# A change to a kernel

A Trainium2 kernel in Tile. Each change is traced through the code before it is run; then its result is given, and at the end why.

## The reference

~~~python
import numpy as np
import jax
import jax.numpy as jnp
def _softmax(x, axis=-1):
    return jax.nn.softmax(x, axis=axis)
def _gelu(x):
    return jax.nn.gelu(x, approximate=True)
def _silu(x):
    return jax.nn.silu(x)
def _sigmoid(x):
    return jax.nn.sigmoid(x)
def _layernorm(x, axis=-1, eps=1e-5):
    m = jnp.mean(x, axis=axis, keepdims=True)
    v = jnp.var(x, axis=axis, keepdims=True)
    return (x - m) / jnp.sqrt(v + eps)
def _scatter_add(tgt, idx, src, axis=0):
    return tgt.at[idx].add(src)
def _segment_sum(src, seg, n):
    return jax.ops.segment_sum(src, seg, n)
kernel_name = 'mk_adj_preln_d2_adj_512_f85b59'
def setup_inputs(seed: int = 0):
    np.random.seed(seed)
    _w = jnp.asarray
    def _rec_inputs():
        import jax
        import jax.numpy as jnp
        _gk = jax.random.key(seed)
        x = -0.0003929 + 0.9999 * jax.random.normal(jax.random.fold_in(_gk, 1), (128, 128, 512), jnp.float32)
        _w = (1.0 + jnp.arange(128, dtype=jnp.float32)) ** -0.5
        _w = _w / _w.mean()
        _pij = jnp.clip(0.0625 * _w[:, None] * _w[None, :], 0.0, 1.0)
        _a = jax.random.uniform(jax.random.fold_in(_gk, 2), (128, 128)) < _pij
        _a = jnp.logical_or(_a, jnp.swapaxes(_a, -1, -2))
        _a = jnp.logical_or(_a, jnp.eye(128, dtype=bool))
        _af = _a.astype(jnp.float32)
        _af = _af * jax.random.uniform(jax.random.fold_in(_gk, 3), (128, 128), jnp.float32, 0.05, 1)
        adj = _af
        return x, adj
    x, adj = _rec_inputs()
    def _L0_gnn_setup():
        import jax, jax.numpy as jnp
        import numpy as np
        B, N, F_IN, F_OUT = (16, 2048, 512, 512)
        key = jax.random.key(seed)
        k1, k2, k3 = jax.random.split(key, 3)
        x = jax.random.normal(k1, (B, N, F_IN), dtype=jnp.float32)
        adj = jax.random.uniform(k2, (N, N), dtype=jnp.float32)
        bound = np.sqrt(6.0 / F_OUT)
        weight = jax.random.uniform(k3, (F_IN, F_OUT), dtype=jnp.float32, minval=-bound, maxval=bound)
        bias = jnp.zeros((F_OUT,), dtype=jnp.float32)
        return {'x': x, 'adj': adj, 'weight': weight, 'bias': bias}
    _L0_gnn_all = _L0_gnn_setup()
    _L0_gnn_in = {k: v for k, v in _L0_gnn_all.items() if k in ('weight', 'bias', )}
    del _L0_gnn_all
    def _L1_gnn_setup():
        import jax, jax.numpy as jnp
        import numpy as np
        B, N, D, H = (4, 2048, 512, 8)
        HD = D // H
        key = jax.random.key(seed)
        ks = jax.random.split(key, 10)
        x = jax.random.normal(ks[0], (B, N, D), dtype=jnp.float32)
        adj = (jax.random.uniform(ks[1], (N, N)) < 0.1).astype(jnp.float32)
        s = 1.0 / np.sqrt(D)
        Wq = jax.random.normal(ks[2], (D, D), dtype=jnp.float32) * s
        Wk = jax.random.normal(ks[3], (D, D), dtype=jnp.float32) * s
        Wv = jax.random.normal(ks[4], (D, D), dtype=jnp.float32) * s
        Wo = jax.random.normal(ks[5], (D, D), dtype=jnp.float32) * s
        bq = jnp.zeros((D,), jnp.float32)
        bk = jnp.zeros((D,), jnp.float32)
        bv = jnp.zeros((D,), jnp.float32)
        bo = jnp.zeros((D,), jnp.float32)
        return {'x': x, 'adj': adj, 'Wq': Wq, 'bq': bq, 'Wk': Wk, 'bk': bk, 'Wv': Wv, 'bv': bv, 'Wo': Wo, 'bo': bo}
    _L1_gnn_all = _L1_gnn_setup()
    _L1_gnn_in = {k: v for k, v in _L1_gnn_all.items() if k in ('Wq', 'bq', 'Wk', 'bk', 'Wv', 'bv', 'Wo', 'bo', )}
    del _L1_gnn_all
    return {
        "x": x,
        "adj": adj,
        "L0_gnn_weight": _L0_gnn_in["weight"],
        "L0_gnn_bias": _L0_gnn_in["bias"],
        "L1_gnn_Wq": _L1_gnn_in["Wq"],
        "L1_gnn_bq": _L1_gnn_in["bq"],
        "L1_gnn_Wk": _L1_gnn_in["Wk"],
        "L1_gnn_bk": _L1_gnn_in["bk"],
        "L1_gnn_Wv": _L1_gnn_in["Wv"],
        "L1_gnn_bv": _L1_gnn_in["bv"],
        "L1_gnn_Wo": _L1_gnn_in["Wo"],
        "L1_gnn_bo": _L1_gnn_in["bo"],
    }
def reference(x, adj, L0_gnn_weight, L0_gnn_bias, L1_gnn_Wq, L1_gnn_bq, L1_gnn_Wk, L1_gnn_bk, L1_gnn_Wv, L1_gnn_bv, L1_gnn_Wo, L1_gnn_bo):
    import jax
    import jax.numpy as jnp
    def _L0_gnn_ref(x, adj, weight, bias):
        import jax, jax.numpy as jnp
        import numpy as np
        B, N, F_IN, F_OUT = (16, 2048, 512, 512)
        deg = adj.sum(axis=1)
        deg_inv_sqrt = jnp.where(deg > 0, jax.lax.rsqrt(deg), 0.0)
        norm_adj = adj * deg_inv_sqrt[:, None] * deg_inv_sqrt[None, :]
        support = jnp.einsum('bni,io->bno', x, weight)
        output = jnp.einsum('nm,bmo->bno', norm_adj, support)
        return output + bias
    def _L1_gnn_ref(x, adj, Wq, bq, Wk, bk, Wv, bv, Wo, bo):
        import jax, jax.numpy as jnp
        import numpy as np
        B, N, D, H = (4, 2048, 512, 8)
        HD = D // H
        b, n, d = x.shape
        q = (x @ Wq + bq).reshape(b, n, H, HD)
        k = (x @ Wk + bk).reshape(b, n, H, HD)
        v = (x @ Wv + bv).reshape(b, n, H, HD)
        scores = jnp.einsum('bqhd,bkhd->bhqk', q, k) / jnp.sqrt(jnp.float32(HD))
        scores = scores + (1.0 - adj)[None, None, :, :] * -1000000000.0
        attn = jax.nn.softmax(scores, axis=-1)
        out = jnp.einsum('bhqk,bkhd->bqhd', attn, v).reshape(b, n, d)
        return out @ Wo + bo
    h = jnp.maximum(_layernorm(x, axis=-1), 0.0)
    x = x + _L0_gnn_ref(h, adj, L0_gnn_weight, L0_gnn_bias)
    h = jnp.maximum(_layernorm(x, axis=-1), 0.0)
    x = x + _L1_gnn_ref(h, adj, L1_gnn_Wq, L1_gnn_bq, L1_gnn_Wk, L1_gnn_bk, L1_gnn_Wv, L1_gnn_bv, L1_gnn_Wo, L1_gnn_bo)
    return x
~~~

## The kernel

This version passes the check below.

~~~python
from contextlib import ExitStack
import concourse.bass as bass
import concourse.tile as tile
from concourse import mybir
from concourse.masks import make_identity
from concourse._compat import with_exitstack
F32 = mybir.dt.float32
U16 = mybir.dt.uint16
AF = mybir.ActivationFunctionType
ALU = mybir.AluOpType
AX = mybir.AxisListType
EPS = 1e-5
NEG = 1e9
A11, A12, S1, A22, S2, S3, S4 = range(7)
W11, T1, W21, T2, W22, T3, T4 = range(7)
P1, P5, P2, P6, P3, P7, P4 = PRODUCTS = (
    (A11, W11),
    (S1, T1),
    (A12, W21),
    (S2, T2),
    (S4, W22),
    (S3, T3),
    (A22, T4),
)
LEFT_AT = {A11: 0, A12: 4, S1: 11, A22: 18, S2: 25, S3: 29, S4: 33}
RIGHT_AT = {W11: 0, T1: 4, W21: 11, T2: 18, W22: 22, T3: 29, T4: 33}
SLOTS = 40
WINOGRAD_LEFT = ((4, 0, 1, True), (1, 1, 3, False), (5, 1, 0, True), (6, 2, 5, True))
WINOGRAD_RIGHT = ((4, 3, 1, True), (1, 1, 0, True), (5, 3, 1, True), (6, 2, 5, True))
PHASES = (((0, 0, 0), (3, 6, 1), (2, 2, 2), (1, 1, 3)), ((6, 3, 3), (5, 5, 0)), ((4, 4, 0),))
FIRST_LEFT = ((4, 0, 3, False), (5, 2, 3, True), (6, 1, 0, True), (2, 0, 2, False), (1, 1, 3, False))
FIRST_RIGHT = ((4, 0, 3, False), (5, 1, 3, True), (6, 2, 0, True), (1, 0, 1, False), (2, 2, 3, False))
SEVEN = ((3, 6, 0, 0), (0, 5, 0, 1), (2, 3, 0, 2), (1, 0, 0, 3), (4, 4, 1, 0), (5, 2, 1, 1), (6, 1, 1, 2))
def twice(t, at, n):
    return t[:, at[0] + n : at[1] + n + 1 : at[1] - at[0], :]
def combine_one(engine, t, at, step):
    out, x, y, minus = step
    engine.tensor_tensor(twice(t, at, out), twice(t, at, x), twice(t, at, y), ALU.subtract if minus else ALU.add)
def combine_within(engine, t, at, steps):
    for step in steps:
        combine_one(engine, t, at, step)
@with_exitstack
def kernel_body(
    ctx: ExitStack,
    tc: tile.TileContext,
    x: bass.AP,
    adj: bass.AP,
    w0: bass.AP,
    b0: bass.AP,
    wq: bass.AP,
    bq: bass.AP,
    wk: bass.AP,
    bk: bass.AP,
    wv: bass.AP,
    bv: bass.AP,
    wo: bass.AP,
    bo: bass.AP,
    out: bass.AP,
):
    nc = tc.nc
    B, N, D = x.shape
    P = 128
    H = 8
    HD = D // H
    NC = D // P
    GB = 4
    NG = B // GB
    SCALE = HD ** -0.5
    const = ctx.enter_context(tc.tile_pool(name="const", bufs=1))
    wp = ctx.enter_context(tc.tile_pool(name="wp", bufs=1))
    dp = ctx.enter_context(tc.tile_pool(name="dp", bufs=1, space=bass.MemoryType.DRAM))
    xp = ctx.enter_context(tc.tile_pool(name="xp", bufs=8))
    hp = ctx.enter_context(tc.tile_pool(name="hp", bufs=2))
    op = ctx.enter_context(tc.tile_pool(name="op", bufs=1))
    qp = ctx.enter_context(tc.tile_pool(name="qp", bufs=1))
    ap = ctx.enter_context(tc.tile_pool(name="ap", bufs=1))
    sp = ctx.enter_context(tc.tile_pool(name="sp", bufs=6))
    ps_c = ctx.enter_context(tc.tile_pool(name="ps_c", bufs=1, space=bass.MemoryType.PSUM))
    ps_t = ctx.enter_context(tc.tile_pool(name="ps_t", bufs=2, space=bass.MemoryType.PSUM))
    def small_bank(name):
        return ps_t.tile([P, 512], F32, tag="bank", name=name)
    bank = {k: ps_c.tile([P, 512], F32, tag=f"bank_{k}", name=f"bank_{k}") for k in ("a0", "a1", "d0", "d1", "b", "c")}
    turn = [0]
    att_buf = [ap.tile([P, H, P], F32, tag=f"att{b}", name=f"att{b}") for b in range(GB)]
    planes = ap.tile([P, H * P], F32, tag="planes", name="planes")
    planes_dram = [dp.tile([P, 2, H * P], U16, tag=f"planes_{b}", name=f"planes_{b}") for b in range(GB)]
    adj_sb, an = (att_buf[2][:, i, :] for i in range(2))
    bias_part, ones = planes[:, 0:D], planes[:, D : D + P]
    nc.sync.dma_start(adj_sb, adj)
    xts = {}
    def load_x(g, halves=(0, 1)):
        for half in halves:
            t = xts[g, half] = xp.tile([P, 2, D], F32, tag="xt", name=f"xt_{g}_{half}")
            b = g * GB + 2 * half
            nc.sync.dma_start(t, x[b : b + 2].rearrange("b n f -> n b f"))
    w_sb, w_dram = {}, {}
    w_buf = [wp.tile([P, SLOTS, P], F32, tag=f"w{i}", name=f"w{i}") for i in range(3)]
    class Weight:
        def __init__(self, t):
            self.t = t
        def blocks(self, k):
            return self.t[:, RIGHT_AT[k] : RIGHT_AT[k] + 4, :].rearrange("p (c r) f -> p c (r f)", c=2)
        def slot(self, k, n):
            return self.t[:, RIGHT_AT[k] + n, :]
    def blocks_in_dram(w):
        return w.rearrange("(k c p) (o f) -> k o p c f", p=P, c=2, f=256)
    def load_w(name, w, t):
        w_sb[name] = Weight(t)
        for k, row, column in ((W11, 0, 0), (W21, 1, 0), (T1, 0, 1), (W22, 1, 1)):
            nc.sync.dma_start(w_sb[name].blocks(k), blocks_in_dram(w)[row, column])
    def keep_w(name):
        w_dram[name] = dp.tile([P, SLOTS, P], F32, tag=f"w_{name}", name=f"wd_{name}")
        nc.sync.dma_start(w_dram[name], w_sb[name].t)
    reloads = []
    def next_buffer():
        reloads.append(None)
        return w_buf[(len(reloads) - 1) % 3]
    def reload_w(name):
        w_sb[name] = Weight(next_buffer())
        nc.sync.dma_start(w_sb[name].t, w_dram[name])
    def load_b(name, b):
        t = const.tile([P, D], F32, name=f"b_{name}")
        nc.sync.dma_start(t, b.partition_broadcast(P))
        return t
    xts[0, 0] = xp.tile([P, 2, D], F32, tag="xt", name="xt_0_0")
    for b in range(2):
        nc.sync.dma_start(xts[0, 0][:, b, :], x[b])
    load_w("0", w0, w_buf[0])
    load_x(0, (1,))
    b0_bc = load_b("0", b0)
    load_x(1)
    load_w("q", wq, w_buf[1])
    bqk = const.tile([P, 2, NC], F32, name="bqk")
    with nc.allow_non_contiguous_dma(reason="two bias vectors, once"):
        nc.sync.dma_start(bqk[:, 0, :], bq.rearrange("(c p) -> p c", p=P))
        nc.sync.dma_start(bqk[:, 1, :], bk.rearrange("(c p) -> p c", p=P))
    load_w("k", wk, w_buf[2])
    bo_bc = load_b("o", bo)
    bv_c = const.tile([P, NC], F32, name="bv_c")
    with nc.allow_non_contiguous_dma(reason="one bias vector, once"):
        nc.sync.dma_start(bv_c, bv.rearrange("(c p) -> p c", p=P))
    load_x(2)
    ident = const.tile([P, P], F32, name="ident")
    mhalf = const.tile([P, 2], F32, name="mhalf")
    ant = const.tile([P, N], F32, name="ant")
    msk = const.tile([P, N], F32, name="msk")
    warm = const.tile([P, 1], F32, name="warm")
    def constants():
        nc.vector.memset(mhalf, -0.5)
        nc.vector.memset(ones, 1.0)
        nc.scalar.activation(warm, mhalf[:, 0:1], AF.Exp)
        make_identity(nc, ident)
        deg = const.tile([P, 1], F32, name="deg")
        nc.vector.tensor_reduce(deg, adj_sb, AX.X, ALU.add)
        degc = const.tile([P, 1], F32, name="degc")
        nc.vector.tensor_scalar(degc, deg, 1.1754944e-38, None, ALU.max)
        dis = const.tile([P, 1], F32, name="dis")
        nc.gpsimd.tensor_tensor(dis, degc, mhalf[:, 0:1], ALU.pow)
        pos = const.tile([P, 1], F32, name="pos")
        nc.vector.tensor_scalar(pos, deg, 0.0, None, ALU.is_gt)
        nc.vector.tensor_scalar(msk, adj_sb, 1.0, NEG, ALU.subtract, ALU.mult)
        ln1(0, 0, (0,))
        ln1(0, 0, (1,))
        disz = const.tile([P, 1], F32, name="disz")
        nc.vector.tensor_tensor(disz, dis, pos, ALU.mult)
        nc.vector.tensor_scalar(an, adj_sb, disz, None, ALU.mult)
        gcn_norm(0, 0)
        gcn_norm(0, 1)
        spin(9)
        pt_an = small_bank("pt_an")
        nc.tensor.transpose(pt_an[:, :N], an, ident)
        nc.vector.tensor_scalar(ant, pt_an[:, :N], disz, None, ALU.mult)
    def combine_w(name, engine, steps=(0, 1, 2, 3)):
        t = w_sb[name].blocks
        for k in steps:
            out, x, y, f = (
                (T3, W22, T1, ALU.subtract),
                (T2, T3, W11, ALU.add),
                (T4, W21, T2, ALU.subtract),
                (T1, T1, W11, ALU.subtract),
            )[k]
            engine.tensor_tensor(t(out), t(x), t(y), f)
    INNER = [((T1, W22), step) for step in FIRST_RIGHT[:3]]
    INNER += [((W21, T4), WINOGRAD_RIGHT[0])]
    INNER += [((T1, W22), step) for step in FIRST_RIGHT[3:]]
    INNER += [((W21, T4), step) for step in WINOGRAD_RIGHT[1:]]
    def combine_inner(name, engine, steps=range(9)):
        for k in steps:
            pair, step = INNER[k]
            combine_one(engine, w_sb[name].t, tuple(RIGHT_AT[b] for b in pair), step)
    wo_rows = []
    def load_wo():
        for y in range(2):
            t = xp.tile([P, 2, D], F32, tag="xt", name=f"wo_{y}")
            nc.sync.dma_start(t, wo[y * 256 : (y + 1) * 256].rearrange("(c p) f -> p c f", p=P))
            wo_rows.extend((t[:, 0], t[:, 1]))
    def output_bias_part(c):
        part = bias_part
        if c == 0:
            nc.vector.tensor_scalar(part, wo_rows[0], bv_c[:, 0:1], None, ALU.mult)
        else:
            nc.vector.scalar_tensor_tensor(part, wo_rows[c], bv_c[:, c : c + 1], part, ALU.mult, ALU.add)
    def output_bias():
        pb = small_bank("pb")
        nc.tensor.matmul(pb, ones, bias_part, start=True, stop=True)
        nc.vector.tensor_tensor(bo_bc, pb, bo_bc, ALU.add)
    third = att_buf[3][:, 0:NC].rearrange("p c f -> p (c f)")
    class Norm:
        def __init__(self, src, name):
            self.src = src
            self.st = sp.tile([P, 2, 6], F32, tag="st", name=f"st_{name}")
            self.mv = sp.tile([P, 2, 2], F32, tag="mv", name=f"mv_{name}")
            self.ve = sp.tile([P, 2], F32, tag="ve", name=f"ve_{name}")
            self.rs = sp.tile([P, 2], F32, tag="rs", name=f"rs_{name}")
            self.nb = sp.tile([P, 2], F32, tag="nb", name=f"nb_{name}")
        def scale(self, js):
            c = slice(js[0], js[-1] + 1)
            for j in js:
                nc.vector.bn_stats(self.st[:, j, :], self.src[:, j, :])
                nc.vector.bn_aggr(self.mv[:, j, :], self.st[:, j, :])
            nc.vector.tensor_scalar(self.ve[:, c], self.mv[:, c, 1], EPS, None, ALU.add)
            nc.gpsimd.tensor_tensor(self.rs[:, c], self.ve[:, c], mhalf[:, c], ALU.pow)
            for j in js:
                nc.gpsimd.tensor_scalar(
                    self.nb[:, j : j + 1], self.mv[:, j, 0:1], self.rs[:, j : j + 1], -1.0, ALU.mult, ALU.mult
                )
    def normalised(src, j, norm, name, start=False):
        rs, nb = norm.rs, norm.nb
        if start:
            h = third
        else:
            h = hp.tile([P, D], F32, tag="h", name=name)
        nc.scalar.activation(h, src[:, j, :], AF.Relu, bias=nb[:, j : j + 1], scale=rs[:, j : j + 1])
        return h
    def add_bias(t, bias):
        nc.gpsimd.tensor_tensor(t, t, bias.unsqueeze(1).to_broadcast([P, t.shape[1], D]), ALU.add)
    class Operands:
        def __init__(self, name):
            self.t = op.tile([P, SLOTS, P], F32, tag=name, name=name)
        def blocks(self, i):
            return self.t[:, LEFT_AT[i] : LEFT_AT[i] + 4, :].rearrange("p (c j) n -> p c j n", c=2)
        def slot(self, i, n):
            return self.t[:, LEFT_AT[i] + n, :]
        def blocks_of(self, b):
            half, j = divmod(b, 2)
            x, y = ((A11, A12), (S1, A22))[half]
            step = LEFT_AT[y] - LEFT_AT[x]
            t = self.t[:, LEFT_AT[x] : LEFT_AT[x] + 2 * step, :].rearrange("p (y s) n -> p y s n", y=2)
            return t[:, :, j : j + 3 : 2, :]
        def combine(self, engine, inner=True, then=None, within=None):
            t, then, within = self.blocks, then or engine, within or engine
            engine.tensor_tensor(t(S3), t(A11), t(S1), ALU.subtract)
            engine.tensor_tensor(t(S1), t(S1), t(A22), ALU.add)
            then.tensor_tensor(t(S2), t(S1), t(A11), ALU.subtract)
            then.tensor_tensor(t(S4), t(A12), t(S2), ALU.subtract)
            if inner:
                combine_within(within, self.t, (LEFT_AT[S1], LEFT_AT[S4]), FIRST_LEFT)
                combine_within(within, self.t, (LEFT_AT[A12], LEFT_AT[A22]), WINOGRAD_LEFT)
    op_mix, op_norm, op_att = (Operands(f"op_{k}") for k in "aho")
    tail = []
    class Projection:
        def __init__(self, a, w, region, weights_stay, first=None, inner=True, whole=None):
            self.a, self.w, self.region, self.stay, self.first = a, w, region, weights_stay, first
            self.inner, self.whole = inner, whole if inner else None
        def matmul(self, out, left, right, start):
            lhsT, rhs = (right, left) if self.stay else (left, right)
            nc.tensor.matmul(out, lhsT, rhs, start=start, stop=True, skip_group_check=True)
        def product(self, out, product, fresh):
            i, k = product
            out = out.rearrange("p (r f) -> p r f", r=2)
            left, right = self.left.blocks(i), self.right.blocks(k)
            for c in range(2):
                for r in range(2):
                    start = fresh and c == 0 and r == 0
                    if self.stay:
                        self.matmul(out[:, r], left[:, c], right[:, c, r * P : (r + 1) * P], start)
                    else:
                        self.matmul(out[:, r], left[:, c, r, :], right[:, c, :], start)
        def seven(self, product, fresh):
            i, k = product
            for x, y, b, place in SEVEN:
                self.matmul(
                    bank[f"d{b}"][:, place * P : (place + 1) * P],
                    self.left.slot(i, x),
                    self.right.slot(k, y),
                    fresh and place == 0,
                )
        def phase(self, out, product, n):
            i, k = product
            for m, (x, y, place) in enumerate(PHASES[n]):
                self.matmul(
                    out[:, place * P : (place + 1) * P],
                    self.left.slot(i, x),
                    self.right.slot(k, y),
                    n == 0 and m == 0,
                )
        def cut(self, half, y):
            t = self.region(half, y)
            return t.rearrange("p r (j f) -> p j r f" if self.stay else "p j (r f) -> p j r f", f=P)
        def add(self, dst, src, f=ALU.add):
            nc.vector.tensor_tensor(dst, dst, src, f)
        @staticmethod
        def diagonal(dst):
            d0, d1 = dst[:, 0, 0, :], dst[:, 1, 1, :]
            return bass.AP(d0.tensor, d0.offset, [d0.ap[0], [d1.offset - d0.offset, 2], d0.ap[-1]])
        def read(self, half, y, src):
            t = self.region(half, y)
            nc.vector.tensor_tensor(t, src.rearrange("p (r f) -> p r f", r=2), t, ALU.add)
        def read_first(self, half, y, src):
            if self.first is None:
                self.read(half, y, src)
            else:
                self.first(self.region(half, y), src.rearrange("p (r f) -> p r f", r=2), y)
        def read_seven(self, half, y, part, first=False):
            dst = self.cut(half, y)
            diagonal = self.diagonal(dst)
            m = [bank[f"d{b}"].rearrange("p (s f) -> p s f", f=P) for b in range(2)]
            columns = m[0][:, 0:2].unsqueeze(2).to_broadcast([P, 2, 2, P])
            if part == 1:
                self.add(dst[:, 1, 0], m[0][:, 3])
                self.add(diagonal, m[1][:, 1:3])
                self.add(dst[:, 0, 1], m[0][:, 2])
                self.add(diagonal, m[0][:, 2:4], ALU.subtract)
                return
            if first and self.first is not None:
                self.first(dst.rearrange("p j r f -> p r j f"), columns, y)
            else:
                self.add(dst.rearrange("p j r f -> p r j f"), columns)
            self.add(diagonal, m[1][:, 0:1].to_broadcast([P, 2, P]))
        def read_phase(self, half, y, src, n):
            dst, m = self.cut(half, y), src.rearrange("p (s f) -> p s f", f=P)
            if n == 0:
                self.add(dst[:, :, 0], m[:, 0:2])
                self.add(self.diagonal(dst), m[:, 2:4])
            elif n == 1:
                self.add(dst[:, 0, 1], m[:, 3])
                self.add(dst[:, 0, 1], m[:, 0])
            else:
                self.add(dst[:, 1], m[:, 0:1].to_broadcast([P, 2, P]))
        def step(self, n):
            a, inner = bank[f"a{turn[0]}"], self.inner
            t, m = self.region(1, 0), bank["c"]
            left = tail.pop(0) if n in (1, 2) and tail else None
            if left:
                left[0]()
            if n == 0:
                self.left, self.right = self.a(), w_sb[self.w]
                self.product(a, P1, True)
                self.read_first(0, 0, a)
            elif n == 1:
                if inner:
                    self.seven(P5, True)
                else:
                    self.product(bank["d0"], P5, True)
            elif n == 2:
                if inner:
                    self.phase(bank["b"], P2, 0)
                else:
                    self.product(bank["b"], P2, True)
            elif n == 3:
                self.product(a, P6, False)
                self.read_first(0, 1, a)
            elif n == 4:
                if inner:
                    self.phase(bank["b"], P2, 1)
                    self.seven(P3, False)
                    self.read_phase(0, 0, bank["b"], 1)
                else:
                    self.product(bank["d0"], P3, False)
            elif n == 5 and self.whole:
                self.phase(m, P4, 0)
                self.product(a, P7, False)
                self.whole(t[:, 0, :], m[:, : 2 * P], 0)
                self.whole(t[:, 1, P:], m[:, 3 * P :], 1)
                self.add(t[:, 0, :P], m[:, 2 * P : 3 * P])
                self.add(t[:, 0, :], a[:, : 2 * P])
                self.add(t[:, 1, P:], a[:, 3 * P :])
                turn[0] = 1 - turn[0]
            elif n == 5:
                self.product(a, P7, False)
                reads = [lambda: self.read_first(1, 0, a), lambda: self.read(1, 1, a)]
                for f in reads if self.stay else reads[::-1]:
                    f()
                turn[0] = 1 - turn[0]
            elif self.whole:
                self.phase(m, P4, 1)
                self.phase(bank["b"], P2, 2)
                self.whole(t[:, 1, :P], m[:, 3 * P :], 1)
                self.add(t[:, 1, :P], m[:, :P])
                self.read_phase(0, 0, bank["b"], 2)
                a = bank[f"a{1 - turn[0]}"]
                self.add(t[:, 1, :P], a[:, 2 * P : 3 * P])
                self.read(1, 1, a)
            elif inner:
                self.phase(bank["b"], P2, 2)
                self.phase(bank["c"], P4, 0)
                self.read_phase(0, 0, bank["b"], 2)
                self.read_phase(1, 0, bank["c"], 0)
                for k in (1, 2):
                    tail.append(
                        (
                            lambda k=k: self.phase(bank["c"], P4, k),
                            lambda k=k: self.read_phase(1, 0, bank["c"], k),
                        )
                    )
            else:
                self.product(bank["c"], P4, True)
                self.read(1, 0, bank["c"])
            if left:
                left[1]()
            if n == 2:
                if inner:
                    self.read_phase(0, 0, bank["b"], 0)
                else:
                    self.read(0, 0, bank["b"])
        def rest(self, n):
            inner = self.inner
            if n == 1:
                if inner:
                    self.read_seven(1, 1, 0, True)
                else:
                    self.read_first(1, 1, bank["d0"])
            elif n == 2 and inner:
                self.read_seven(1, 1, 1)
            elif n == 4:
                if inner:
                    self.read_seven(0, 1, 0)
                    self.read_seven(0, 1, 1)
                else:
                    self.read(0, 1, bank["d0"])
        def last(self):
            self.phase(bank["c"], P4, 2)
            self.read_phase(1, 0, bank["c"], 2)
        def steps(self):
            steps = [[lambda n=n: self.step(n), lambda n=n: self.rest(n)] for n in range(7)]
            if self.whole:
                steps[6].append(self.last)
            return steps
    scale1, op_a, op_h, op_o = {}, {}, {}, {}
    hs = {}
    def ln1(g, half, js=(0, 1)):
        if (g, half) not in scale1:
            scale1[g, half] = Norm(xts[g, half], f"1_{g}_{half}")
        scale1[g, half].scale(js)
    def gcn_norm(g, b):
        half, j = divmod(b, 2)
        hs[g, b] = normalised(xts[g, half], j, scale1[g, half], f"h_{g}_{b}", g == 1 and b == 2)
    def gcn_mix(g, b):
        if b == 0:
            op_a[g] = op_att if g == 1 else op_mix
        h = hs.pop((g, b))
        pa = small_bank(f"pa_{g}_{b}")
        for c in range(NC):
            nc.tensor.matmul(pa[:, c * P : (c + 1) * P], h[:, c * P : (c + 1) * P], ant, start=True, stop=True)
        src = pa.rearrange("p (y c n) -> p y c n", y=2, c=2)
        if g == 1 and b < 2:
            nc.vector.tensor_copy(op_a[g].blocks_of(b), src)
        else:
            nc.scalar.copy(op_a[g].blocks_of(b), src)
    def gcn_operands(g):
        op_a[g].combine(nc.vector if g < 3 else nc.gpsimd, g > 1, within=nc.gpsimd)
    def gcn_residual(g, half, js=(0, 1)):
        add_bias(xts[g, half][:, js[0] : js[-1] + 1, :], b0_bc)
    def residual_projection(g, a, w, inner):
        def region(half, y):
            return xts[g, half][:, :, y * 256 : (y + 1) * 256]
        return Projection(a, w, region, False, None, inner).steps()
    def gcn_weight(g):
        return residual_projection(g, lambda: op_a[g], "0", g > 1)
    def gcn_weight_plain(b):
        half, j = divmod(b, 2)
        w = w_sb["0"].blocks
        out = bank[("d0", "d1", "b", "c")[b]]
        for y, rows in enumerate(((w(W11), w(W21)), (w(T1), w(W22)))):
            for c in range(NC):
                block = ((A11, A12), (S1, A22))[half][c // 2]
                nc.tensor.matmul(
                    out[:, y * 256 : (y + 1) * 256],
                    op_a[0].slot(block, 2 * (c % 2) + j),
                    rows[c // 2][:, c % 2, :],
                    start=(c == 0),
                    stop=(c == NC - 1),
                )
        t = xts[0, half][:, j, :]
        nc.vector.tensor_tensor(t, out, t, ALU.add)
    def spin(n):
        for _ in range(n):
            nc.tensor.matmul(bank["a1"][:, :P], ones, ones, start=True, stop=True)
    scale2 = {}
    def ln2(g, half, js=(0, 1)):
        if (g, half) not in scale2:
            scale2[g, half] = Norm(xts[g, half], f"2_{g}_{half}")
        scale2[g, half].scale(js)
    def norm_h(g, b):
        half, j = divmod(b, 2)
        hs[g, b] = normalised(xts[g, half], j, scale2[g, half], f"h2_{g}_{b}", g == 0 and b == 2)
    def transpose_h(g, b):
        if b == 0:
            op_h[g] = op_norm
        h2 = hs.pop((g, b))
        pt = small_bank(f"pt_{g}_{b}")
        for c in range(NC):
            nc.tensor.transpose(pt[:, c * P : (c + 1) * P], h2[:, c * P : (c + 1) * P], ident)
        nc.scalar.copy(op_h[g].blocks_of(b), pt.rearrange("p (y c n) -> p y c n", y=2, c=2))
    def attention_operands(g):
        op_h[g].combine(nc.vector if g < 2 else nc.gpsimd, g > 0, within=nc.gpsimd)
    def attention_residual(g, half):
        add_bias(xts[g, half], bo_bc)
    qs, ks, vs = {}, {}, {}
    def qk(g, i):
        nm, store = (("q", qs), ("k", ks))[i]
        def region(half, y):
            if g not in store:
                store[g] = qp.tile([P, NC, GB * P], F32, tag=nm, name=f"{nm}_{g}")
            return store[g][:, 2 * y : 2 * y + 2, half * 256 : (half + 1) * 256]
        def first(dst, src, y):
            for r in range(2):
                oc = 2 * y + r
                nc.scalar.activation(dst[:, r], src[:, r], AF.Identity, bias=bqk[:, i, oc : oc + 1], scale=1.0)
        def part(dst, src, r):
            nc.scalar.activation(dst, src, AF.Identity, bias=bqk[:, i, r : r + 1], scale=1.0)
        return Projection(lambda: op_h[g], nm, region, True, first, g > 0, part if i == 1 else None).steps()
    def values(g):
        def region(half, y):
            if g not in vs:
                vs[g] = qp.tile([P, GB, D], F32, tag="v", name=f"v_{g}")
            return vs[g][:, 2 * half : 2 * half + 2, y * 256 : (y + 1) * 256]
        def first(dst, src, y):
            nc.scalar.copy(dst, src)
        return Projection(lambda: op_h[g], "v", region, False, first, g > 0).steps()
    maxima, sums = {}, {}
    def scores(g, b):
        cols = slice(b * P, (b + 1) * P)
        if b == 3:
            pair = [small_bank(f"pss_{g}_{b}_{p}") for p in range(2)]
        else:
            pair = [bank[k] for k in (("b", f"a{1 - turn[0]}") if b == 1 else ("d0", "d1"))]
        pss = [t.rearrange("q (c k) -> q c k", c=NC) for t in pair]
        for c in range(NC):
            for p in range(2):
                rows = slice(p * HD, (p + 1) * HD)
                nc.tensor.matmul(pss[p][:, c, :], qs[g][rows, c, cols], ks[g][rows, c, cols], start=True, stop=True)
        for p in range(2):
            dst = att_buf[b][:, p * NC : (p + 1) * NC, :]
            if masked_apart(g, b):
                nc.scalar.activation(dst, pss[p], AF.Copy, scale=SCALE)
            else:
                mask = msk.unsqueeze(1).to_broadcast([P, NC, P])
                nc.vector.scalar_tensor_tensor(dst, pss[p], SCALE, mask, ALU.mult, ALU.add)
    def masked_apart(g, b):
        return b == 3 and g < NG - 1
    def add_mask(g, b):
        att = att_buf[b]
        nc.gpsimd.tensor_tensor(att, att, msk.unsqueeze(1).to_broadcast([P, H, P]), ALU.add)
    def row_max(g, b):
        nmx = maxima[g, b] = sp.tile([P, H], F32, tag="nmx", name=f"nmx_{g}_{b}")
        nc.vector.tensor_reduce(nmx, att_buf[b], AX.X, ALU.max, negate=True)
    def exponentials(g, b, first, last):
        att, nmx = att_buf[b], maxima[g, b]
        if first == 0:
            sums[g, b] = sp.tile([P, H], F32, tag="sm", name=f"sm_{g}_{b}")
        sm = sums[g, b]
        for h in range(first, last):
            nc.scalar.activation(
                att[:, h, :], att[:, h, :], AF.Exp, bias=nmx[:, h : h + 1], scale=1.0, accum_out=sm[:, h : h + 1]
            )
    def softmax_end(g, b):
        att = att_buf[b]
        rsm = sp.tile([P, H], F32, tag="rsm", name=f"rsm_{g}_{b}")
        nc.vector.reciprocal(rsm, sums.pop((g, b)))
        nc.gpsimd.tensor_tensor(att, att, rsm.unsqueeze(2).to_broadcast([P, H, P]), ALU.mult)
    def split_att(g, b):
        halves = att_buf[b].bitcast(U16).rearrange("q h (k z) -> q z (h k)", z=2)
        two = planes.bitcast(U16).rearrange("q (z j) -> q z j", z=2)
        nc.scalar.copy(two, halves)
        nc.sync.dma_start(planes_dram[b], two)
    def turn_att(g, b):
        nc.sync.dma_start_transpose(out=att_buf[b].bitcast(U16), in_=planes_dram[b].rearrange("q z j -> (q z) j"))
    def transpose_att(g, b):
        att = att_buf[b]
        for p in range(2):
            pt = small_bank(f"paT_{g}_{b}_{p}")
            for c in range(NC):
                nc.tensor.transpose(pt[:, c * P : (c + 1) * P], att[:, p * NC + c, :], ident)
            dst = att[:, p * NC : (p + 1) * NC, :].rearrange("k c q -> k (c q)")
            nc.scalar.copy(dst, pt)
    def attend(g, b):
        if b == 0:
            op_o[g] = op_mix if g == NG - 1 else op_att
        aT = att_buf[b]
        if b == 2 or b == 3:
            po = small_bank(f"po_{g}_{b}")
        else:
            po = bank["b" if b == 0 else f"a{1 - turn[0]}"]
        for c in range(NC):
            for p in range(2):
                h = 2 * c + p
                nc.tensor.matmul(
                    po[p * HD : (p + 1) * HD, c * P : (c + 1) * P],
                    vs[g][:, b, h * HD : (h + 1) * HD],
                    aT[:, p * NC + c, :],
                    start=True,
                    stop=True,
                )
        nc.scalar.copy(op_o[g].blocks_of(b), po.rearrange("p (y c n) -> p y c n", y=2, c=2))
    def output_operands(g):
        op_o[g].combine(nc.vector if g == NG - 1 else nc.gpsimd, g < NG - 1, nc.gpsimd)
    def attention_out(g):
        inner = g < NG - 1
        return residual_projection(g, lambda: op_o[g], "o" if inner else "o last", inner)
    def store_half(g, half, cols=slice(0, D)):
        b = g * GB + 2 * half
        nc.sync.dma_start(out[b : b + 2].rearrange("b n f -> n b f")[:, :, cols], xts[g, half][:, :, cols])
    plan = {}
    def at(slot, place, f, *args):
        plan.setdefault((slot, place), []).append((f, *args))
    for t in range(-1, NG + 1):
        last = t == NG - 1
        if 0 <= t - 1 < NG - 1:
            g = t - 1
            if last:
                at(t, "Q0b", row_max, g, 2)
                at(t, "Q2", exponentials, g, 2, 0, H // 2)
                at(t, "Q3", exponentials, g, 2, H // 2, H)
                at(t, "Q3b", softmax_end, g, 2)
                at(t, "K0b", row_max, g, 3)
                at(t, "K2", exponentials, g, 3, 0, H // 2)
                at(t, "K3", exponentials, g, 3, H // 2, H)
                at(t, "K3", transpose_att, g, 2)
                at(t, "K4", softmax_end, g, 3)
                at(t, "K6b", transpose_att, g, 3)
            else:
                at(t, "W2b", row_max, g, 2)
                at(t, "W4", exponentials, g, 2, 0, H // 2)
                at(t, "W5", exponentials, g, 2, H // 2, H)
                at(t, "W6", softmax_end, g, 2)
                at(t, "Q1b", split_att, g, 2)
                at(t, "Q4", turn_att, g, 2)
                at(t, "Q0b", row_max, g, 3)
                at(t, "Q2", exponentials, g, 3, 0, H // 2)
                at(t, "Q3", exponentials, g, 3, H // 2, H)
                at(t, "Q4", softmax_end, g, 3)
                at(t, "Q6b", split_att, g, 3)
                at(t, "K2", turn_att, g, 3)
            for b in range(GB):
                at(t, "V0", attend, g, b)
        if t == 0:
            at(0, "Q0b", ln2, 1, 0)
            at(0, "Q1b", ln2, 1, 1)
            at(0, "K6", norm_h, 1, 0)
            at(0, "K6", norm_h, 1, 1)
            at(1, "W0", transpose_h, 1, 0)
            at(1, "W0", norm_h, 1, 2)
            at(1, "W1", transpose_h, 1, 1)
            at(1, "W1", norm_h, 1, 3)
            at(1, "W2", transpose_h, 1, 2)
            at(1, "W3", transpose_h, 1, 3)
            at(1, "W3", attention_operands, 1)
            at(2, "W6", attention_residual, 1, 0)
            at(2, "W6", attention_residual, 1, 1)
        elif 1 <= t + 1 < NG and t >= 0:
            g = t + 1
            at(t, "V0", ln2, g, 0)
            at(t, "V0", ln2, g, 1)
            at(t, "V5b", norm_h, g, 0)
            at(t, "V6", norm_h, g, 1)
            at(t, "Y1", transpose_h, g, 0)
            at(t, "Y1", norm_h, g, 2)
            at(t, "Y2", transpose_h, g, 1)
            at(t, "Y2", norm_h, g, 3)
            at(t, "Y3", transpose_h, g, 2)
            at(t, "Y4", transpose_h, g, 3)
            at(t, "Y5", attention_operands, g)
            at(t + 1, "W6", attention_residual, g, 0)
            at(t + 1, "W6", attention_residual, g, 1)
        if 1 < t <= NG:
            at(t, "Y3" if t == NG else "Q3" if last else "W3", store_half, t - 2, 1)
        if 3 <= t + 2 < NG:
            at(t, "W0", load_x, t + 2, (0,))
            at(t, "W4" if t > 1 else "W0", load_x, t + 2, (1,))
        if 2 <= t + 2 < NG:
            g = t + 2
            at(t, "Q3b", ln1, g, 0)
            at(t, "Q6b", ln1, g, 1)
            places = (("Q6b", "K1"), ("K0b", "K2"), ("K1b", "K3"), ("K2b", "K5"))
            for b, (norm, mix) in enumerate(places):
                at(t, norm, gcn_norm, g, b)
                at(t, mix, gcn_mix, g, b)
            at(t, "K5" if t > 0 else "V1b", gcn_operands, g)
            at(t, "Y1" if t > 0 else "K3", gcn_residual, g, 0)
            at(t, "Y2" if t > 0 else "K3", gcn_residual, g, 1)
        if 0 <= t < NG:
            g = t
            for b in (0, 1, 3, 2):
                at(t, "V0", scores, g, b)
            if t > 0:
                at(t, "V0", output_operands, t - 1)
            at(t, "V3b", row_max, g, 0)
            at(t, "V3b", exponentials, g, 0, 0, H // 2)
            at(t, "V4b", exponentials, g, 0, H // 2, H)
            at(t, "V6", softmax_end, g, 0)
            if last:
                at(t, "V5b", row_max, g, 1)
                at(t, "V5b", exponentials, g, 1, 0, H // 2)
                at(t, "V6", exponentials, g, 1, H // 2, H)
                at(t, "Y1b", softmax_end, g, 1)
                at(t, "Y2", transpose_att, g, 0)
                at(t, "Y4", transpose_att, g, 1)
            else:
                if t > 0:
                    at(t, "Y3b", row_max, g, 1)
                    at(t, "Y4", exponentials, g, 1, 0, H // 2)
                    at(t, "Y5b", exponentials, g, 1, H // 2, H)
                    at(t + 1, "W0", softmax_end, g, 1)
                    if t + 1 == NG - 1:
                        at(t + 1, "K0", transpose_att, g, 1)
                else:
                    at(t, "V4b", row_max, g, 1)
                    at(t, "V5b", exponentials, g, 1, 0, H // 2)
                    at(t, "V6", exponentials, g, 1, H // 2, H)
                    at(t + 1, "W1b", softmax_end, g, 1)
                at(t, "Y2b", split_att, g, 0)
                at(t, "Y6", turn_att, g, 0)
                if t + 1 < NG - 1:
                    at(t + 1, "W3b", split_att, g, 1)
                    at(t + 1, "Q0", turn_att, g, 1)
                at(*((t, "Y4") if t > 0 else (1, "W6")), add_mask, g, 3)
        if last:
            g = t
            at(t, "Y0", row_max, g, 2)
            at(t + 1, "W0", combine_w, "o last", nc.gpsimd)
            at(t, "Y1", exponentials, g, 2, 0, H)
            at(t, "Y1b", row_max, g, 3)
            at(t, "Y2b", softmax_end, g, 2)
            at(t, "Y3", exponentials, g, 3, 0, H)
            at(t, "Y4b", softmax_end, g, 3)
            at(t, "Y6", transpose_att, g, 2)
            at(t + 1, "W0", transpose_att, g, 3)
            for b in range(GB):
                at(t + 1, "W0", attend, g, b)
            at(t + 1, "W0", output_operands, g)
            at(t + 1, "Y4", store_half, g, 0, slice(0, 256))
            at(t + 1, "Y5", store_half, g, 0, slice(256, 512))
            at(t + 1, "Y6", store_half, g, 1, slice(256, 512))
    uses = ["v", "o"]
    for t in range(2, NG + 1):
        uses += ["0"] if t + 1 < NG else []
        uses += ["q", "k", "v"] if t < NG else []
        uses += ["o" if t < NG else "o last"]
    uses = iter(uses)
    def prefetch():
        for name in uses:
            if name == "o last":
                load_w(name, wo, next_buffer())
            else:
                reload_w(name)
            return
    def block(t, kind, g, dense_of):
        dense = dense_of(g) if 0 <= g < NG else None
        for n in range(7):
            for place, part in ((f"{kind}{n}", 0), (f"{kind}{n}b", 1), (f"{kind}{n}c", 2)):
                for f, *args in plan.get((t, place), ()):
                    f(*args)
                if dense is not None and part < len(dense[n]):
                    if n == 3 and part == 0 and t > 0 and (t, kind) != (1, "W"):
                        prefetch()
                    dense[n][part]()
    def prologue():
        constants()
        spin(5)
        gcn_mix(0, 0)
        gcn_mix(0, 1)
        ln1(0, 1)
        combine_w("0", nc.vector, (0, 1, 2))
        gcn_residual(0, 0, (0,))
        gcn_norm(0, 2)
        gcn_weight_plain(0)
        gcn_residual(0, 0, (1,))
        gcn_mix(0, 2)
        gcn_norm(0, 3)
        ln1(1, 0)
        ln1(1, 1)
        gcn_weight_plain(1)
        gcn_residual(0, 1)
        gcn_mix(0, 3)
        gcn_norm(1, 0)
        gcn_norm(1, 1)
        gcn_weight_plain(2)
        gcn_mix(1, 0)
        gcn_norm(1, 2)
        gcn_mix(1, 1)
        gcn_norm(1, 3)
        for b in (2, 3):
            gcn_mix(1, b)
        for half in range(2):
            gcn_residual(1, half)
        ln2(0, 0)
        gcn_operands(1)
        gcn_weight_plain(3)
        combine_w("0", nc.vector, (3,))
        ln2(0, 1)
        for n, product in enumerate(gcn_weight(1)):
            if n == 1:
                norm_h(0, 0)
                norm_h(0, 1)
            elif n == 2:
                transpose_h(0, 0)
                norm_h(0, 2)
            elif n == 3:
                transpose_h(0, 1)
                norm_h(0, 3)
                combine_w("q", nc.gpsimd)
            elif n == 4:
                transpose_h(0, 2)
            elif n == 5:
                transpose_h(0, 3)
                attention_operands(0)
            product[0]()
            product[1]()
        load_w("v", wv, op_att.t)
        load_wo()
        for n in range(4):
            at(0, f"Q{n}b", combine_w, "k", nc.vector, (n,))
            at(0, f"K{n}b", combine_w, "v", nc.vector, (n,))
            at(0, f"K{n + 2}", output_bias_part, n)
        at(0, "Q0", combine_inner, "0", nc.gpsimd)
        at(0, "Q2", keep_w, "0")
        at(0, "K0", combine_inner, "q", nc.gpsimd)
        at(0, "K2", keep_w, "q")
        at(1, "W0", combine_inner, "v", nc.gpsimd)
        at(1, "W2", keep_w, "v")
        at(1, "W3", load_w, "o", wo, op_att.t)
        at(0, "V0", combine_inner, "k", nc.gpsimd)
        at(0, "V2", keep_w, "k")
        at(1, "Q3b", combine_w, "o", nc.gpsimd)
        at(1, "K0", combine_inner, "o", nc.gpsimd)
        at(1, "K0", keep_w, "o")
        at(0, "V1", output_bias)
        at(1, "K1", attention_residual, 0, 0)
        at(1, "K5", attention_residual, 0, 1)
    with tc.manual_schedule(
        engines={
            mybir.EngineType.PE,
            mybir.EngineType.DVE,
            mybir.EngineType.Activation,
            mybir.EngineType.Pool,
            mybir.EngineType.SP,
        }
    ):
        prologue()
        for t in range(NG + 1):
            if t > 0:
                block(t, "W", t + 1, gcn_weight)
            if t < NG:
                block(t, "Q", t, lambda g: qk(g, 0))
                block(t, "K", t, lambda g: qk(g, 1))
                block(t, "V", t, values)
            block(t, "Y", t - 1, attention_out)
            if 0 < t < NG:
                store_half(t - 1, 0)
            elif t == NG:
                store_half(t - 1, 1, slice(0, 256))
_INS = [
    "x",
    "adj",
    "L0_gnn_weight",
    "L0_gnn_bias",
    "L1_gnn_Wq",
    "L1_gnn_bq",
    "L1_gnn_Wk",
    "L1_gnn_bk",
    "L1_gnn_Wv",
    "L1_gnn_bv",
    "L1_gnn_Wo",
    "L1_gnn_bo",
]
_OUTS = [((128, 128, 512), "float32")]
def kernel(**inputs):
    import numpy as _np
    import concourse.bacc as _bacc
    import concourse.tile as _tile
    from concourse import mybir as _mybir
    from concourse.bass_utils import run_bass_kernel_spmd as _run
    nc = _bacc.Bacc("TRN2", target_bir_lowering=False, num_devices=1)
    arrays, args = {}, []
    for name in _INS:
        a = _np.ascontiguousarray(inputs[name])
        arrays[f"in_{name}_dram"] = a
        args.append(nc.dram_tensor(f"in_{name}_dram", a.shape, _mybir.dt.from_np(a.dtype), kind="ExternalInput").ap())
    for i, (shape, dtype) in enumerate(_OUTS):
        dt = _mybir.dt.from_np(_np.dtype(dtype))
        args.append(nc.dram_tensor(f"out_{i}_dram", shape, dt, kind="ExternalOutput").ap())
    with _tile.TileContext(nc) as tc:
        kernel_body(tc, *args)
    r = _run(nc, [arrays], core_ids=[0])
    got = tuple(r.results[0][f"out_{i}_dram"] for i in range(len(_OUTS)))
    return got[0]
~~~

## The check

Each version is built for the chip and then run in the instruction-level simulator with its race detector on. The run must end, and the outputs must be finite and agree with the reference within bounds. A version can fail by a data race, a semaphore race, a deadlock, NaN or inf, wrong values, a read of memory that it has not written, or a refusal by the build. The simulator fills memory that was never written with NaN and refuses most reads of bytes that still belong to an earlier tile. Tile gives a tile its slot at its first write; tiles of one tag take their slots in the order in which the code first writes them, while other ready work may be reordered; a deadlock over slots is found when the kernel is built.

## Change 1, to the kernel above

~~~diff
--- before.py
+++ after.py
@@ -618,30 +618,20 @@
         last = t == NG - 1
         if 0 <= t - 1 < NG - 1:
             g = t - 1
-            if last:
-                at(t, "Q0b", row_max, g, 2)
-                at(t, "Q2", exponentials, g, 2, 0, H // 2)
-                at(t, "Q3", exponentials, g, 2, H // 2, H)
-                at(t, "Q3b", softmax_end, g, 2)
-                at(t, "K0b", row_max, g, 3)
-                at(t, "K2", exponentials, g, 3, 0, H // 2)
-                at(t, "K3", exponentials, g, 3, H // 2, H)
-                at(t, "K3", transpose_att, g, 2)
-                at(t, "K4", softmax_end, g, 3)
-                at(t, "K6b", transpose_att, g, 3)
-            else:
-                at(t, "W2b", row_max, g, 2)
-                at(t, "W4", exponentials, g, 2, 0, H // 2)
-                at(t, "W5", exponentials, g, 2, H // 2, H)
-                at(t, "W6", softmax_end, g, 2)
-                at(t, "Q1b", split_att, g, 2)
-                at(t, "Q4", turn_att, g, 2)
-                at(t, "Q0b", row_max, g, 3)
-                at(t, "Q2", exponentials, g, 3, 0, H // 2)
-                at(t, "Q3", exponentials, g, 3, H // 2, H)
-                at(t, "Q4", softmax_end, g, 3)
-                at(t, "Q6b", split_att, g, 3)
-                at(t, "K2", turn_att, g, 3)
+            at(t, "W0b", row_max, g, 2)
+            at(t, "W1b", split_att, g, 1)
+            at(t, "W2", exponentials, g, 2, 0, H // 2)
+            at(t, "W3", exponentials, g, 2, H // 2, H)
+            at(t, "W4b", row_max, g, 3)
+            at(t, "W4b", softmax_end, g, 2)
+            at(t, "W5", exponentials, g, 3, 0, H // 2)
+            at(t, "W5", turn_att, g, 1)
+            at(t, "W6", exponentials, g, 3, H // 2, H)
+            at(t, "Q0b", softmax_end, g, 3)
+            at(t, "Q1b", split_att, g, 2)
+            at(t, "Q4", split_att, g, 3)
+            at(t, "Q5", turn_att, g, 2)
+            at(t, "K0", turn_att, g, 3)
             for b in range(GB):
                 at(t, "V0", attend, g, b)
         if t == 0:
@@ -680,13 +670,13 @@
             at(t, "W4" if t > 1 else "W0", load_x, t + 2, (1,))
         if 2 <= t + 2 < NG:
             g = t + 2
-            at(t, "Q3b", ln1, g, 0)
-            at(t, "Q6b", ln1, g, 1)
-            places = (("Q6b", "K1"), ("K0b", "K2"), ("K1b", "K3"), ("K2b", "K5"))
+            at(t, "Q0b", ln1, g, 0)
+            at(t, "Q2b", ln1, g, 1)
+            places = (("Q1b", "Q3"), ("Q2", "Q4"), ("Q4b", "Q6"), ("Q5", "K1"))
             for b, (norm, mix) in enumerate(places):
                 at(t, norm, gcn_norm, g, b)
                 at(t, mix, gcn_mix, g, b)
-            at(t, "K5" if t > 0 else "V1b", gcn_operands, g)
+            at(t, "K1" if t > 0 else "V1b", gcn_operands, g)
             at(t, "Y1" if t > 0 else "K3", gcn_residual, g, 0)
             at(t, "Y2" if t > 0 else "K3", gcn_residual, g, 1)
         if 0 <= t < NG:
@@ -708,22 +698,17 @@
                 at(t, "Y4", transpose_att, g, 1)
             else:
                 if t > 0:
-                    at(t, "Y3b", row_max, g, 1)
-                    at(t, "Y4", exponentials, g, 1, 0, H // 2)
-                    at(t, "Y5b", exponentials, g, 1, H // 2, H)
-                    at(t + 1, "W0", softmax_end, g, 1)
-                    if t + 1 == NG - 1:
-                        at(t + 1, "K0", transpose_att, g, 1)
+                    at(t, "V6b", row_max, g, 1)
+                    at(t, "Y1", exponentials, g, 1, 0, H // 2)
+                    at(t, "Y2", exponentials, g, 1, H // 2, H)
+                    at(t, "Y4", softmax_end, g, 1)
                 else:
                     at(t, "V4b", row_max, g, 1)
                     at(t, "V5b", exponentials, g, 1, 0, H // 2)
                     at(t, "V6", exponentials, g, 1, H // 2, H)
                     at(t + 1, "W1b", softmax_end, g, 1)
-                at(t, "Y2b", split_att, g, 0)
+                at(t, "Y3b", split_att, g, 0)
                 at(t, "Y6", turn_att, g, 0)
-                if t + 1 < NG - 1:
-                    at(t + 1, "W3b", split_att, g, 1)
-                    at(t + 1, "Q0", turn_att, g, 1)
                 at(*((t, "Y4") if t > 0 else (1, "W6")), add_mask, g, 3)
         if last:
             g = t
~~~

### Trace

1. The diff, in order.
- Hunk 1 (`0 <= t - 1 < NG - 1`): the `if last` split goes. Every slot t now runs, for g = t-1: `row_max`, `exponentials`, `softmax_end`, `split_att`, `turn_att` on att_buf[1], [2], [3], mostly in block W. Touches `planes`, planes_dram[1..3], tags nmx, sm, rsm.
- Hunk 2: `ln1`, `gcn_norm`, `gcn_mix`, `gcn_operands` of g = t+2 move earlier. Touches tag h (2 slots), Norm tags (6), PSUM tag bank (2), op_mix.
- Hunk 3: for t > 0, softmax of (t,1) moves to V6b..Y4; `split_att(g,0)` moves from Y2b to Y3b; the old split, turn and transpose of b = 1 go, replaced in hunk 1.

2. Do the places of hunk 1 run in every slot? NG = 128/4 = 32. Block W runs for t = 1..32 and walks the plan even where `dense` is None (t = 31 gives g = 32). So t = 31 executes its W places too.

3. att_buf[1], first trip t = 1, g = 0. Iteration t = 0 registers `at(t + 1, "W1b", softmax_end, g, 1)`; iteration t = 1 then appends `split_att` to the same key (1,"W1b"). The list keeps that order: softmax_end, then split. `turn_att(0,1)` follows at W5, `attend` at V0. Middle trip t = 10: row_max(9,1) at (9,V6b), exponentials Y1 and Y2, softmax_end Y4, split (10,W1b), turn (10,W5). At t = 31 the pair is (30,1), in the same places, and `transpose_att(30,1)` at K0 is gone, so no second transpose occurs. Order is sound.

4. `planes` in sequence: (t,0) Y3b, then (t,1) W1b, (t,2) Q1b, (t,3) Q4. Each is an ACT copy followed by an SP DMA into its own planes_dram[b]. The next ACT copy overwrites a tile the DMA reads, a tracked dependency on a tile. Does a late user of `ones` or `bias_part` see split data? Their last reader is `output_bias` at (0,V1), before (0,Y3b). Both transposing DMAs and plain ones are issued from `nc.sync`; the Trainium skill's DMA page counts the transposes issued from SP as one stream, so no second transposing stream appears.

5. att_buf[2], t = 1: scores(0,2) at (0,V0) added the mask on VectorE, since `masked_apart` needs b == 3. row_max W0b, exponentials W2 and W3, softmax_end W4b, split Q1b, turn Q5, attend V0. Sound, also at t = 31.

6. att_buf[3]: who adds its mask, and when? `masked_apart(g, b)` returns `b == 3 and g < NG - 1`, so scores(g,3) writes only `pss * SCALE`. The mask comes from `at(*((t, "Y4") if t > 0 else (1, "W6")), add_mask, g, 3)`, which the diff keeps as context. Middle trip, g = 9: add_mask at (9,Y4), row_max at (10,W4b). Mask first, sound. Last, g = 30: add_mask at (30,Y4), row_max at (31,W4b), sound.

7. First trip, g = 0: add_mask(0,3) sits at (1,W6). The new places at t = 1 are `row_max, g, 3` at W4b, `exponentials, g, 3, 0, H // 2` at W5, `exponentials, g, 3, H // 2, H` at W6. Formerly row_max stood at Q0b, after W6. Now W4b and W5 precede W6. Within (1,W6), add_mask was registered by iteration 0 and comes ahead of the second exponentials.

8. Could Tile restore the order? It honours accesses in the order traced; `add_mask` reads and writes att_buf[3] in place, so it is ordered after the W5 exponentials, not before. No race results, only a wrong sequence.

9. Numbers for batch 3 (g = 0, b = 3). row_max is over unmasked scores. Heads at indices 0..3 take exp of unmasked scores, with sums over all 128 keys. Then add_mask adds `(adj - 1) * 1e9`, about -1e9 where adj is 0 and still -5e8 at adj = 0.5. softmax_end at Q0b multiplies by 1/sum, leaving entries of the order -1e7 or larger in magnitude. Heads 4..7 are masked and then exponentiated against an unmasked maximum. Off-edge entries become 0; where adj entries below 1 carry a huge penalty too, all of a row may underflow, giving sum 0.

10. Does that give inf or NaN? In adj every entry is below 1 (uniform 0.05 to 1, times an edge bit). So msk is at most about -1e9·(1-adj), roughly -1e6 or worse even near adj = 0.999. After subtracting an unmasked maximum, exp gives 0 for nearly every key of every row. Then sm = 0 for heads 4..7, `nc.vector.reciprocal(rsm, ...)` takes 1/0 = inf, and `att * rsm` is 0·inf = NaN. In the passing order the maximum was masked, so the largest exp was 1 and the sum at least 1. This corrects step 9: not merely finite errors but inf in rsm, then NaN in att_buf[3].

11. The accumulator and zero sums: `accum_out=sm[...]` is written per head, by those same exponentials, so the zeros are real values rather than unwritten memory. NaN passes through split and turn as raw 16-bit halves, and through `attend(0,3)` into op_att, then into out. Winograd sums in `combine` mix blocks S1, A22 with A11, A12, spreading NaN to the rest of group 0.

12. Hunk 2, slots: norm Q1b, Q2; mix Q3, Q4; norm Q4b, Q5; mix Q6, K1. At most two h tiles live, matching bufs=2. op_mix is first rewritten at Q3; the W projection's deferred `tail` phases read it in steps Q1 and Q2, earlier. At K1 the mix of b = 3 is registered ahead of `gcn_operands`. For t ≥ 1 load_x stands at W0 and W4, before ln1 at Q0b and Q2b. No slot cycle.

13. Tags nmx and sm hold six; per group four are made, each finished long before its sixth successor. `small_bank` use stays local to each call. No new operand kind reaches an engine.

14. Weighing: the build meets nothing new, and no unordered access was found. The certain fault is add_mask(0,3) behind row_max and the first exponentials in slot 1. Its first symptom should be a zero softmax sum, inf from the reciprocal, then NaN. Finite wrong values in heads 0..3 arise too, but non-finite values would be caught ahead of a comparison. Forecast: inf or NaN, with wrong values as the lesser alternative.

Verdict before the run: it produces NaN or inf (chance of passing: 2 in 100).

### Result

The version produced NaN or inf.

~~~text
NonfiniteError: rsm_0_3_960 has 65536 nonfinite elements, 50%
~~~

## Trying a fix

Step 7 found it, and steps 9 and 10 the inf. `rsm_0_3` is group 0, batch 3; 65536 = 128·4·128 is heads 4..7 through `rsm.unsqueeze(2).to_broadcast`, half of 128·8·128. `add_mask(0,3)` must precede `row_max` at (1,W4b); (0,Y4) matches every other group.

~~~diff
--- before.py
+++ after.py
@@ -710,5 +710,5 @@
                 at(t, "Y3b", split_att, g, 0)
                 at(t, "Y6", turn_att, g, 0)
-                at(*((t, "Y4") if t > 0 else (1, "W6")), add_mask, g, 3)
+                at(t, "Y4", add_mask, g, 3)
         if last:
             g = t
~~~

`scores(0,3)` writes att_buf[3] at (0,V0), and block Y walks its plan even without products, so the mask lands before the maximum and all exponentials; the largest exponent is then 0 and every sum at least 1. No tile or slot is added, and `msk` is long built. `third` was last read in the prologue. The remaining risk is a second fault in the moved `gcn_mix` or transposing DMAs, which trace as ordered, so a pass is likely. Chance of passing: 90 in 100.

The patched version passed the check.

The run confirms the order of `add_mask` in slot 1; it was not made on a chip. The patch cures the fault and keeps all of the change's moves; it gives up only the later place on the Pool queue, behind `combine_inner` of "v" at `(1, "W0")`. "matches every other group" is false: group 31 gets no `add_mask`; its `scores` adds the mask. Hunks 1 to 3 passed together with the patch; none was run alone.

## Why change 1 failed

The rule comes from the code: where `masked_apart` holds, the separate `add_mask` must precede the row maximum and every exponential of that batch. The original kernel held `row_max` of batch 3 at "Q0b", behind the special place "W6" in slot 1, and that alone protected the first group. A chip would be harmed too, since the traced order itself is wrong.

The trace in hindsight. Steps 7 and 10 decided it.

Step 11 is false in "spreading NaN to the rest of group 0": `region(0, 0)` takes only P1 and P2, built from A11 and A12, so batches 0 and 1 keep columns 0 to 255 clean of it. The spread itself was not run, since the check stopped at `rsm`.

Step 12 is false in "For t ≥ 1 load_x stands at W0 and W4": at t = 1 both halves stand at "W0".

The finite errors of heads 0..3 share this cause, and the patched version has neither.

To carry over. When a change moves row maxima or exponentials in a slot plan, check each separately scheduled mask addition against them, including the first slot where its place is a special case.
